# Router stage re-split into four chunks and woven, with the token transposes, into the second-layer row products

A Trainium2 kernel in raw Bass, reviewed for correctness before it was run.

## The reference

~~~python
import numpy as np
import jax
import jax.numpy as jnp
def _softmax(x, axis=-1):
    return jax.nn.softmax(x, axis=axis)
def _gelu(x):
    return jax.nn.gelu(x, approximate=True)
def _silu(x):
    return jax.nn.silu(x)
def _sigmoid(x):
    return jax.nn.sigmoid(x)
def _layernorm(x, axis=-1, eps=1e-05):
    m = jnp.mean(x, axis=axis, keepdims=True)
    v = jnp.var(x, axis=axis, keepdims=True)
    return (x - m) / jnp.sqrt(v + eps)
def _scatter_add(tgt, idx, src, axis=0):
    return tgt.at[idx].add(src)
def _segment_sum(src, seg, n):
    return jax.ops.segment_sum(src, seg, n)
kernel_name = 'mk_gps_d1_gnn_r8_c28eea'
def setup_inputs(seed: int=0):
    np.random.seed(seed)
    _w = jnp.asarray
    def _rec_inputs():
        import jax
        import jax.numpy as jnp
        _gk = jax.random.key(seed)
        x = -8.776e-05 + 1 * jax.random.normal(jax.random.fold_in(_gk, 1), (1250, 1024), jnp.float32)
        src = jax.random.randint(jax.random.fold_in(_gk, 2), (40000,), 0, 1250, jnp.int32)
        dst = jax.random.randint(jax.random.fold_in(_gk, 3), (40000,), 0, 1250, jnp.int32)
        _o = jnp.argsort(dst, stable=True)
        src = src[_o]
        dst = dst[_o]
        return (x, src, dst)
    x, src, dst = _rec_inputs()
    def _L0_gnn_setup():
        import math
        import jax, jax.numpy as jnp
        import numpy as np
        N_NODES = 625
        N_EDGES = 20000
        D_IN = 1024
        D_OUT = 1024
        BN_EPS = 1e-05
        def _positional_encoding(n, d):
            pos = jnp.arange(n, dtype=jnp.float32)[:, None]
            div = jnp.exp(jnp.arange(0, d, 2, dtype=jnp.float32) * (-math.log(10000.0) / d))
            ang = pos * div
            pe = jnp.stack([jnp.sin(ang), jnp.cos(ang)], axis=-1).reshape(n, d)
            return pe
        def _gcn_conv(x, W, b, src, dst, dinv):
            xw = x @ W
            norm = (dinv[src] * dinv[dst])[:, None]
            agg = jax.ops.segment_sum(xw[src] * norm, dst, num_segments=x.shape[0])
            agg = agg + xw * (dinv * dinv)[:, None]
            return agg + b
        key = jax.random.key(seed)
        ks = jax.random.split(key, 8)
        x = jax.random.normal(ks[0], (N_NODES, D_IN), dtype=jnp.float32)
        src = jax.random.randint(ks[1], (N_EDGES,), 0, N_NODES, dtype=jnp.int32)
        dst = jax.random.randint(ks[2], (N_EDGES,), 0, N_NODES, dtype=jnp.int32)
        s1 = 1.0 / math.sqrt(D_IN)
        s2 = 1.0 / math.sqrt(D_OUT)
        W1 = jax.random.uniform(ks[3], (D_IN, D_OUT), jnp.float32, -s1, s1)
        b1 = jnp.zeros((D_OUT,), jnp.float32)
        gamma = jnp.ones((D_OUT,), jnp.float32)
        beta = jnp.zeros((D_OUT,), jnp.float32)
        W2 = jax.random.uniform(ks[4], (D_OUT, D_OUT), jnp.float32, -s2, s2)
        b2 = jnp.zeros((D_OUT,), jnp.float32)
        return {'x': x, 'src': src, 'dst': dst, 'W1': W1, 'b1': b1, 'gamma': gamma, 'beta': beta, 'W2': W2, 'b2': b2}
    _L0_gnn_all = _L0_gnn_setup()
    _L0_gnn_in = {k: v for k, v in _L0_gnn_all.items() if k in ('W1', 'b1', 'gamma', 'beta', 'W2', 'b2')}
    del _L0_gnn_all
    def _L0_mix_setup():
        import jax, jax.numpy as jnp
        import numpy as np
        B, S, D = (4, 512, 1024)
        H, DH, F = (16, 64, 256)
        EPS = 1e-08
        key = jax.random.key(seed)
        ks = jax.random.split(key, 7)
        return {'hidden_states': jax.random.normal(ks[0], (B, S, D), dtype=jnp.float32), 'Wq': jax.random.normal(ks[1], (D, D), dtype=jnp.float32) / np.sqrt(D), 'Wk': jax.random.normal(ks[2], (D, D), dtype=jnp.float32) / np.sqrt(D), 'Wv': jax.random.normal(ks[3], (D, D), dtype=jnp.float32) / np.sqrt(D), 'proj': jax.random.normal(ks[4], (DH, F), dtype=jnp.float32) / np.sqrt(DH), 'Wo': jax.random.normal(ks[5], (D, D), dtype=jnp.float32) / np.sqrt(D), 'bo': jnp.zeros((D,), dtype=jnp.float32)}
    _L0_mix_all = _L0_mix_setup()
    _L0_mix_in = {k: v for k, v in _L0_mix_all.items() if k in ('Wq', 'Wk', 'Wv', 'proj', 'Wo', 'bo')}
    del _L0_mix_all
    def _L0_ffn_setup():
        import jax, jax.numpy as jnp
        import numpy as np
        B, T, C = (4, 256, 1024)
        E, F, K = (8, 256, 2)
        key = jax.random.key(seed)
        k0, k1, k2, k3 = jax.random.split(key, 4)
        s = lambda d: 1.0 / np.sqrt(d)
        x = jax.random.normal(k0, (B, T, C), dtype=jnp.float32)
        Wr = jax.random.normal(k1, (E, C), dtype=jnp.float32) * s(C)
        W1 = jax.random.normal(k2, (E, 2 * F, C), dtype=jnp.float32) * s(C)
        W2 = jax.random.normal(k3, (E, C, F), dtype=jnp.float32) * s(F)
        return {'x': x, 'Wr': Wr, 'W1': W1, 'W2': W2}
    _L0_ffn_all = _L0_ffn_setup()
    _L0_ffn_in = {k: v for k, v in _L0_ffn_all.items() if k in ('Wr', 'W1', 'W2')}
    del _L0_ffn_all
    return {'x': x, 'src': src, 'dst': dst, 'L0_gnn_W1': _L0_gnn_in['W1'], 'L0_gnn_b1': _L0_gnn_in['b1'], 'L0_gnn_gamma': _L0_gnn_in['gamma'], 'L0_gnn_beta': _L0_gnn_in['beta'], 'L0_gnn_W2': _L0_gnn_in['W2'], 'L0_gnn_b2': _L0_gnn_in['b2'], 'L0_mix_Wq': _L0_mix_in['Wq'], 'L0_mix_Wk': _L0_mix_in['Wk'], 'L0_mix_Wv': _L0_mix_in['Wv'], 'L0_mix_proj': _L0_mix_in['proj'], 'L0_mix_Wo': _L0_mix_in['Wo'], 'L0_mix_bo': _L0_mix_in['bo'], 'L0_ffn_Wr': _L0_ffn_in['Wr'], 'L0_ffn_W1': _L0_ffn_in['W1'], 'L0_ffn_W2': _L0_ffn_in['W2']}
def reference(x, src, dst, L0_gnn_W1, L0_gnn_b1, L0_gnn_gamma, L0_gnn_beta, L0_gnn_W2, L0_gnn_b2, L0_mix_Wq, L0_mix_Wk, L0_mix_Wv, L0_mix_proj, L0_mix_Wo, L0_mix_bo, L0_ffn_Wr, L0_ffn_W1, L0_ffn_W2):
    import jax
    import jax.numpy as jnp
    def _L0_gnn_ref(x, src, dst, W1, b1, gamma, beta, W2, b2):
        import math
        import jax, jax.numpy as jnp
        import numpy as np
        N_NODES = 625
        N_EDGES = 20000
        D_IN = 1024
        D_OUT = 1024
        BN_EPS = 1e-05
        def _positional_encoding(n, d):
            pos = jnp.arange(n, dtype=jnp.float32)[:, None]
            div = jnp.exp(jnp.arange(0, d, 2, dtype=jnp.float32) * (-math.log(10000.0) / d))
            ang = pos * div
            pe = jnp.stack([jnp.sin(ang), jnp.cos(ang)], axis=-1).reshape(n, d)
            return pe
        def _gcn_conv(x, W, b, src, dst, dinv):
            xw = x @ W
            norm = (dinv[src] * dinv[dst])[:, None]
            agg = jax.ops.segment_sum(xw[src] * norm, dst, num_segments=x.shape[0])
            agg = agg + xw * (dinv * dinv)[:, None]
            return agg + b
        n = x.shape[0]
        x = x + _positional_encoding(n, x.shape[1])
        deg = jax.ops.segment_sum(jnp.ones_like(dst, dtype=x.dtype), dst, num_segments=n) + 1.0
        dinv = deg ** (-0.5)
        h = _gcn_conv(x, W1, b1, src, dst, dinv)
        mu = h.mean(axis=0)
        var = h.var(axis=0)
        h = (h - mu) * jax.lax.rsqrt(var + BN_EPS) * gamma + beta
        h = jax.nn.relu(h)
        h = _gcn_conv(h, W2, b2, src, dst, dinv)
        return jax.nn.relu(h)
    def _L0_mix_ref(hidden_states, Wq, Wk, Wv, proj, Wo, bo):
        import jax, jax.numpy as jnp
        import numpy as np
        B, S, D = (4, 512, 1024)
        H, DH, F = (16, 64, 256)
        EPS = 1e-08
        b, s, _ = hidden_states.shape
        def heads(x):
            return x.reshape(b, s, H, DH).transpose(0, 2, 1, 3)
        q = heads(hidden_states @ Wq)
        k = heads(hidden_states @ Wk)
        v = heads(hidden_states @ Wv)
        q_prime = jax.nn.relu(q @ proj)
        k_prime = jax.nn.relu(k @ proj)
        kv = jnp.einsum('bhsf,bhsd->bhfd', k_prime, v)
        attn = jnp.einsum('bhsf,bhfd->bhsd', q_prime, kv)
        norm = jnp.einsum('bhsf,bhf->bhs', q_prime, k_prime.sum(axis=2))[..., None]
        attn = attn / (norm + EPS)
        attn = attn.transpose(0, 2, 1, 3).reshape(b, s, D)
        return attn @ Wo + bo
    def _L0_ffn_ref(x, Wr, W1, W2):
        import jax, jax.numpy as jnp
        import numpy as np
        B, T, C = (4, 256, 1024)
        E, F, K = (8, 256, 2)
        Bb, Tt, Cc = x.shape
        flat = x.reshape(-1, Cc)
        N = flat.shape[0]
        logits = flat @ Wr.T
        weights, ids = jax.lax.top_k(logits, K)
        weights = jax.nn.softmax(weights, axis=-1)
        rows = jnp.arange(N)[:, None]
        router_weights = jnp.zeros((N, E), dtype=flat.dtype).at[rows, ids].add(weights)
        h = jnp.einsum('nc,efc->nef', flat, W1)
        val, gate = (h[..., :F], h[..., F:])
        act = val * jax.nn.silu(gate)
        expert_outputs = jnp.einsum('nef,ecf->nec', act, W2)
        out = jnp.einsum('nec,ne->nc', expert_outputs, router_weights)
        return out.reshape(Bb, Tt, Cc)
    xn = _layernorm(x, axis=-1)
    x = x + _L0_gnn_ref(xn, src, dst, L0_gnn_W1, L0_gnn_b1, L0_gnn_gamma, L0_gnn_beta, L0_gnn_W2, L0_gnn_b2) + _L0_mix_ref(xn[None], L0_mix_Wq, L0_mix_Wk, L0_mix_Wv, L0_mix_proj, L0_mix_Wo, L0_mix_bo)[0]
    x = x + _L0_ffn_ref(_layernorm(x, axis=-1)[None], L0_ffn_Wr, L0_ffn_W1, L0_ffn_W2)[0]
    return x
_drawn_inputs = setup_inputs
def setup_inputs(seed=0):
    import zlib
    import numpy as np
    out = dict(_drawn_inputs(seed))
    spreads = {'L0_gnn_b1': (0.0, 0.1),
     'L0_gnn_gamma': (1.0, 0.2),
     'L0_gnn_beta': (0.0, 0.1),
     'L0_gnn_b2': (0.0, 0.1),
     'L0_mix_bo': (0.0, 0.1)}
    factors = {}
    for name, (base, spread) in spreads.items():
        noise = np.random.default_rng([zlib.crc32(name.encode()), seed]).standard_normal(out[name].shape)
        drawn = base * np.exp(spread * noise) if base else spread * noise
        out[name] = jnp.asarray(drawn.astype(out[name].dtype))
    for name, factor in factors.items():
        out[name] = (out[name] * factor).astype(out[name].dtype)
    return out
~~~

## The kernel before

This version passed the check below.

Parts that the change does not touch are left out, as marked.

~~~python
from contextlib import ExitStack
import numpy as np
import concourse.bass as bass
from concourse import mybir
F32 = mybir.dt.float32
F32R = mybir.dt.float32r
BF16 = mybir.dt.bfloat16
F16 = mybir.dt.float16
I16 = mybir.dt.int16
I32 = mybir.dt.int32
U32 = mybir.dt.uint32
ALU = mybir.AluOpType
ACT = mybir.ActivationFunctionType
AX = mybir.AxisListType
N, D = 1250, 1024
T = 125
NT = N // T
ROWS = (slice(0, 112), slice(112, T))
LAND = 16 * len(ROWS)
KD = D // 128
CW = 418
NP = 3 * CW
NE = 40000
CH = 125
NCH = NE // CH
GC = 4
NG = NCH // GC
SPAN = 24
KW = NT * SPAN
NPD = 1280
KEY_STEP = 2048
ROUND_OFF = 12582912.0
HEADS, DH, FEAT = 16, 64, 256
PAIRS = HEADS // 2
EXP, FF = 8, 256
BN_EPS, LN_EPS, ATT_EPS = 1e-5, 1e-5, 1e-8
COMBOS = ((0, 0), (0, 1), (1, 0))
def slab_steps():
    s = []
    for p in range(PAIRS):
        s += [("K", p), ("Q", p)]
    s += [("O", f) for f in range(KD)]
    s += [("H", 1, f) for f in range(KD)] + [("H", 2, f) for f in range(KD)]
    return s
SLABS = slab_steps()
SLAB = {k: n for n, k in enumerate(SLABS)}
ROWS_AT = SLAB[("H", 2, 0)]
CHUNKS = ((0, 4), (4, 7), (7, 10))
LAST = len(CHUNKS) - 1
def groups_within():
    share = {("V", 1): 1, ("V", 2): 2, ("V", 3): 2, ("K", 0): 4, ("Q", 0): 4}
    for i in range(4, NT):
        share[("V", i)] = 3
    for p in range(1, PAIRS):
        share[("K", p)], share[("Q", p)] = 6, 1
    within, g = {}, 0
    for key in [("V", i) for i in range(NT)] + SLABS:
        n = share.get(key, 0)
        within[key] = list(range(g, g + n))
        g += n
    assert g == NG
    return within
WITHIN = groups_within()
LN_TILES = ((0, 1), (1, 2), (2, 4), (4, 6), (6, 8), (8, 10))
PARTS = {0: (), 1: (5,), 4: (3, 4, 6, 7), 6: (2, 3, 5, 6)}
V_PARTS = {1: (7,), 2: (5, 7), 3: (2, 5, 7)}
NDX = 4
def steps():
    def with_split(key, then=[], copied=4):
        n = SLAB[key] + 1
        split = [("P", n)] if n < len(SLABS) else []
        inside = WITHIN[key][:4]
        pieces = [("EO", g) for g in inside]
        o = (pieces + split if key == ("K", 0) else split + pieces) + [("E", g) for g in inside[:copied]] + then
        o += [("E", g) for g in inside[copied:]] + [key]
        return o + [("EO", g) for g in WITHIN[key][4:]]
    ln = lambda *tiles: [("LN", i) for i in tiles]
    wv = lambda *kts: [("WV", kt) for kt in kts]
    o = ln(0) + [("LNS", 0), ("LNB", 0)] + wv(0) + [("XT", 0)] + wv(1, 2, 3) + ln(1) + [("LNS", 1)] + wv(4)
    o += [("LNB", 1)] + wv(5, 6, 7)
    for i in range(NT):
        g, behind = WITHIN[("V", i)], WITHIN.get(("V", i + 1), [])
        o += [("EO", n) for n in g[2:]] + [("E", n) for n in g[:1]]
        o += [("XT", i + 1)] if i + 1 < NT else []
        o += [("E", n) for n in g[1:2]]
        if i == 0:
            o.append(("BASE",))
        if i % 2 == 0 and i + 2 < NT:
            o += ln(i + 2, i + 3) + [("LNS", i // 2 + 2)]
        ready = [("EO", n) for n in behind[:2]]
        o += (ready if i else []) + [("V", i)] + [("E", n) for n in g[2:]]
        if i + 2 < NT:
            o.append(("LNB", i + 2))
        o += {0: [("BASE2",)] + ready, 5: [("WR",)], 7: [("P", 0)], 8: [("MP",)]}.get(i, [])
    o += with_split(("K", 0), [("XC",)]) + [("VL", 0)] + with_split(("Q", 0))
    for p in range(PAIRS):
        more = p + 1 < PAIRS
        o += [("KK", p, 0), ("KK", p, 1), ("KK", p, 2)]
        for i in range(3, NT):
            o += [("KV", p, i - 3), ("KK", p, i)] + {4: [("QE", p, 0)], 7: [("QE", p, 1)]}.get(i, [])
        o += [("KV", p, NT - 3), ("KV", p, NT - 2)] + ([("RH", p - 1)] if p else []) + [("QP", p, 0, 0), ("KV", p, NT - 1), ("KC", p),
              ("QP", p, 0, 1), ("S", p)]
        if not more:
            o += [("QP", p, 1, 0), ("QP", p, 1, 1), ("AT", p, 0), ("AT", p, 1), ("RC", p), ("RH", p)]
            continue
        o += with_split(("K", p + 1), [("VL", p + 1)])
        behind = WITHIN[("K", p + 1)][4:]
# ... lines 108 to 110 left out
    for f in range(KD):
        if f == KD - 1:
            o += [("DT",), ("ZP", 1, 0)]
        then = {3: [("RP", 0), ("RP", 1)], 4: [("RP", 2)], 6: [("DG",)]}.get(f, [])
        o += with_split(("O", f), then + ([("OT", f - 1)] if f else []))
        if f == 0:
            o.append(("XD",))
        if f == 1:
            o += [("X",), ("RL",)]
    for layer in (1, 2):
        for t in range(KD):
            if layer == 1 and t == 0:
                o.append(("OT", KD - 1))
            if t + 1 < KD:
                o.append(("ZP", layer, t + 1))
            if layer == 2 and t >= KD - 2:
                o.append(("P", ROWS_AT + t - KD + 4))
            if layer == 2 and t == KD - 1:
                o += [("P", ROWS_AT + 4), ("P", ROWS_AT + 5)]
            o.append(("Z", layer, t))
            if layer == 2 and t == 0:
                o.append(("HT", KD - 1))
            if layer == 2 and t == 1:
                o.append(("P", ROWS_AT + 1))
        for f in range(KD if layer == 1 else 0):
            o += with_split(("H", layer, f))
            if f == 4:
                o.append(("ZP", 2, 0))
            if f:
                o.append(("HT", f - 1))
    o += [("P", ROWS_AT + 6), ("P", ROWS_AT + 7)]
    for i in range(NT):
        if i == 6:
            o += [("RT", 0), ("RK", 0)]
        if i == 7:
            o += [("PX", 0), ("RW", 0), ("SL", 0)]
        if i == 9:
            o += [("RT", 1), ("RK", 1)]
        o.append(("N", i))
        if i:
            o.append(("FT", i - 1))
        o += [("LN2", i), ("FL", i)]
        if i == 5:
            o.append(("R", 0))
        if i == 8:
            o.append(("R", 1))
    o += [("PX", 1), ("RW", 1), ("SL", 1), ("FT", NT - 1), ("R", LAST), ("RT", LAST), ("RK", LAST), ("PX", LAST),
          ("RW", LAST), ("SL", LAST)]
    return o
ORDER = steps()
INNER = {("XT", i) for i in range(1, NT)} | {("AT", p, 1) for p in range(PAIRS - 1)}
AMID = {6: ("RT", 0), 7: ("PX", 0), 9: ("RT", 1)}
PSUM_KINDS = {"DG", "DT", "Z", "H", "HT", "XT", "V", "K", "Q", "KK", "QP", "AT",
              "O", "OT", "N", "FT", "R", "RT", "PX"}
ACT_KINDS = PSUM_KINDS - {"OT", "PX", "DG", "DT", "Q", "N"} | {"P", "ZP", "KC", "S", "RH", "LNB", "MP", "RP", "QE", "WV", "VL"}
DVE_KINDS = {"ZP", "Z", "P", "XT", "WV", "VL", "K", "QE", "KK", "S", "QP", "RC", "RH", "OT", "N", "DG", "DT",
             "FL", "FT", "RK", "RW", "SL", "MP", "RP"}
def numbered(kinds, order=ORDER):
    return {k: n + 1 for n, k in enumerate(k for k in order if k[0] in kinds)}
FULL = numbered(PSUM_KINDS)
ACTED = numbered(ACT_KINDS)
DVED = numbered(DVE_KINDS)
def places_of():
    place, before, last, turn = {}, {}, {}, 0
    for k in ORDER:
        if k[0] not in PSUM_KINDS:
            continue
        if k[0] == "KK":
            place[k] = turn
            before[k] = last.get(turn) if k[2] == 0 else before[("KK", k[1], 0)] if k[2] < 3 else ("KK", k[1], k[2] - 3)
            last[turn] = k
            continue
        if k[0] == "OT" or k in INNER:
            place[k] = 1 - turn
        elif k[0] in ("R", "RT"):
            place[k] = 2 + (k[0] == "RT")
        elif k[0] == "PX":
            place[k] = 3
        else:
            place[k] = turn
            turn = 1 - turn
        before[k] = last.get(place[k])
        last[place[k]] = k
    return place, before
SLOT, BEFORE = places_of()
RT_ = 105
NRT = 4
CAP = NRT * RT_
ROUNDS = -(-N // CAP)
LIST = ROUNDS * CAP
HALVES = FF // 128
WS = 2 * HALVES
NFL = 2
NWS = EXP * WS
# ... lines 205 to 219 left out
ROUND = round_steps()
WIDE = numbered({"XE", "OUT"}, ROUND)
NARROW = numbered({"GA", "VA"}, ROUND)
R_FULL = numbered({"XE", "OUT", "GA", "VA"}, ROUND)
R_ACT = numbered({"WP", "W2P", "XE", "GA", "VA", "OUT"}, ROUND)
R_DVE = numbered({"WP", "W2P", "XE", "VA"}, ROUND)
WIDE_KEYS, NARROW_KEYS = list(WIDE), list(NARROW)
def build(nc, x, src_cols, dst_cols, dst_groups, slabs, wv, w1, w2, wr, proj, feat_rows, consts, turns, tie,
          iota, keys, eye, pe, blank, before, list_blank, tokens, expert_at, b2_rows, out):
    ctx = ExitStack()
    with ctx:
        sem = lambda name: ctx.enter_context(nc.semaphore(name))
        small = lambda name, shape, dt=F32: ctx.enter_context(nc.sbuf_tensor(name, shape, dt))
# ... lines 233 to 254 left out
        BIG = 2 * KD * NP * 4
# ... lines 256 to 259 left out
        R = BIG + 24576
# ... lines 261 to 295 left out
        XS = R + 50176
# ... lines 297 to 299 left out
        ZT = XS + 30720
# ... lines 301 to 364 left out
        slot = [ctx.enter_context(nc.psum_tensor(f"slot{s}", [128, 1536], F32)) for s in range(2)]
        kvb = ctx.enter_context(nc.psum_tensor("kvb", [128, 512], F32))
        lsb = ctx.enter_context(nc.psum_tensor("lsb", [128, 512], F32))
# ... lines 368 to 371 left out
        xn_d = nc.dram_tensor("xn_d", [N, D], F32, kind="Internal").ap()
        v_d = nc.dram_tensor("v_d", [N, D], F32, kind="Internal").ap()
        h_d = nc.dram_tensor("h_d", [KD, T, NT * 128], F32, kind="Internal").ap()
        adj_d = nc.dram_tensor("adj_d", [T, NPD, NT], F32, kind="Internal").ap()
        mix_d = nc.dram_tensor("mix_d", [N, D], F32, kind="Internal").ap()
        at_d = nc.dram_tensor("at_d", [KD, 2, 128, NP], F32, kind="Internal").ap()
        list_d = nc.dram_tensor("list_d", [EXP * LIST, 2], F32, kind="Internal").ap()
        flat_d = nc.dram_tensor("flat_d", [N + CAP, D], F32, kind="Internal").ap()
# ... lines 380 to 491 left out
        def _(sp):
# ... lines 493 to 540 left out
            def load_att(t):
                for q in range(2):
                    sp.dma_start(big[q][:, t, :].bitcast(F32), at_d[t, q]).then_inc(at_landed[t], 16)
            def load_ws(m):
                sp.dma_start(ws_raw[m % 4][:, :], w1[m]).then_inc(ws_landed[m % 4], 16)
            def load_w2(e):
                sp.dma_start(w2_raw[:, :, :].rearrange("p a c -> p (a c)"), w2[e]).then_inc(w2_landed, 16)
            for k in ORDER:
# ... lines 549 to 552 left out
                elif k[0] == "XT":
                    i = k[1]
                    if i + NDX < NT:
                        sp.wait_ge(psum_full, FULL[k])
                        sp.wait_ge(xn_stored[i % NDX], LAND * (i // NDX + 1))
                        load_x(i + NDX)
# ... lines 559 to 610 left out
                elif k == ("QE", PAIRS - 1, 1):
                    sp.wait_ge(psum_full, FULL[("Q", PAIRS - 1)])
                    sp.wait_ge(att_stored, 32 * (PAIRS - 2))
                    for t in range(3):
# ... lines 615 to 631 left out
                elif k == ("N", 0):
                    sp.wait_ge(psum_full, FULL[("Z", 2, KD - 1)])
                    sp.wait_ge(dve_done, DVED[("Z", 2, KD - 1)])
                    sp.wait_ge(mix_stored[0], LAND * (KD - 1))
# ... lines 636 to 643 left out
                elif k[0] == "FL":
# ... lines 645 to 649 left out
                    if j + 2 < NT:
                        load_xm(j + 2)
            sp.wait_ge(psum_full, FULL[("N", NT - 1)])
            for m in range(4):
                load_ws(m)
# ... lines 655 to 678 left out
        def _(pool):
# ... lines 680 to 682 left out
            pool.memset(wr_p[0][:, :].bitcast(F32), 0.0)
            pool.memset(wr_p[1][:, :].bitcast(F32), 0.0).then_inc(wr_zeroed, 1)
            for q in range(2):
                pool.memset(big[q][:, :, N:NP].bitcast(F32), 0.0).then_inc(memset_done, 1)
            pool.wait_ge(x_landed[NDX - 1], LAND)
            pool.dma_start(adj_d.rearrange("p d j -> (p d j)").rearrange("(a b) -> a b", a=128), eye).then_inc(eye_in, 16)
            pool.wait_ge(bases_ready, 1)
            pool.wait_ge(eye_in, 16)
            for g in range(NG):
                if g == WITHIN[("Q", 0)][0]:
                    pool.wait_ge(psum_full, FULL[("V", NT - 1)])
                    for q in range(2):
                        pool.memset(v_p[q][:, :, 64:128].bitcast(F32), 1.0 - q).then_inc(v_ones, 1)
# ... lines 696 to 758 left out
        def _(act):
            links = [0]
            def link(ins):
                links[0] += 1
                ins.then_inc(achain, 1)
                act.wait_ge(achain, links[0])
            def done(k, ins, free=True):
                ins.then_inc(act_done, 1)
            copy = lambda o, i, **kw: act.activation(o, i, ACT.Copy, **kw)
            for k in ORDER:
# ... lines 769 to 771 left out
                if kind in PSUM_KINDS:
                    u, s = FULL[k], SLOT[k]
                    ps = sums[s]
                    if kind not in ("Z", "DG", "DT"):
                        act.wait_ge(psum_full, u)
                elif kind == "QE":
                    ps = sums[SLOT[("Q", k[1])]]
                    act.wait_ge(psum_full, FULL[("Q", k[1])])
                if kind == "LNS":
                    a, b = LN_TILES[k[1]]
# ... lines 782 to 787 left out
                elif kind == "LNB":
                    i = k[1]
                    act.wait_ge(rstd_ready, 1 + [a <= i < b for a, b in LN_TILES].index(True))
                    x_ = dx[i % NDX][:, :]
                    act.activation(x_, x_, ACT.Identity, bias=nmean[:, i:i + 1],
# ... lines 793 to 824 left out
                elif kind == "O":
                    f = k[1]
                    act.wait_ge(*((psum_full, FULL[("OT", f - 1)]) if f else (rows_in, 16)))
                    act.activation(chunks(mixt[:, :]), cols(ps), ACT.Identity, bias=boc[:, f:f + 1]
                                   ).then_inc(act_done, 1)
                elif kind == "ZP":
                    _, layer, t = k
                    act.wait_ge(xs_scaled, (layer - 1) * KD + t + 1)
                    if t >= 2:
                        act.wait_ge(psum_full, FULL[("Z", layer, t - 2)])
                    if layer == 1 and t == 1:
                        act.wait_ge(mix_stored[0], LAND * (KD - 1))
                    copy(xs_p[t % 2][0][:, :, :], xs_raw[t % 2][:, :, :]).then_inc(act_done, 1)
                elif kind == "Z":
                    _, layer, t = k
                    act.wait_ge(z_scaled, (layer - 1) * KD + t + 1)
                    copy(big[0][:, t, :], ztmp[t % 2][:, :]).then_inc(act_done, 1)
                elif kind == "P":
                    n = k[1]
# ... lines 844 to 847 left out
                    if part >= 2:
                        act.wait_ge(psum_full, FULL[("Z", 2, KD - 2 if part < 4 else KD - 1)]) if part > 2 else None
                        copy(rows_p[part][0], slab_raw[n % 2][:, :]).then_inc(act_done, 1)
                        continue
                    if n:
                        act.wait_ge(psum_full, FULL[SLABS[n - 2] if n >= 2 else ("V", NT - 1)])
                    copy(slab_p[n % 2][0][:, :, :], slab_raw[n % 2][:, :].rearrange("p (k c) -> p k c", c=128)
                         ).then_inc(act_done, 1)
# ... lines 856 to 869 left out
                elif kind in ("XT", "FT"):
                    i = k[1]
                    copy(big[0][:, :, T * i:T * i + T], blocks(ps, KD, T, 128)).then_inc(act_done, 1)
                elif kind == "V":
                    i = k[1]
# ... lines 875 to 920 left out
                elif kind == "RH":
                    p = k[1]
                    act.wait_ge(dve_done, DVED[("RC", p)])
                    hi = att_p[0][:, :] if p < PAIRS - 1 else big[0][:, p, :]
                    copy(hi, num[:, :]).then_inc(act_done, 1)
                elif kind == "LN2":
                    i = k[1]
# ... lines 928 to 930 left out
                elif kind == "R":
                    a, b = CHUNKS[k[1]]
                    if k[1]:
                        act.wait_ge(psum_full, FULL[("RT", k[1] - 1)])
                    pad = (T * (b - a)) % 2
                    copy(lgt[:, 0:T * (b - a)], ps[:2 * EXP, pad:pad + T * (b - a)]).then_inc(act_done, 1)
# ... lines 937 to 996 left out
        def _(dve):
# ... lines 998 to 1090 left out
            for k in ORDER:
# ... lines 1092 to 1133 left out
                elif kind == "XC":
                    dve.wait_ge(psum_full, FULL[("V", NT - 1)])
                    count_items()
                elif kind == "XD":
# ... lines 1138 to 1145 left out
                elif kind == "DG":
                    dve.wait_ge(psum_full, u)
                    ts(chunks(ztmp[0][:, :]), cols(ps), 1.0, ALU.max).then_inc(deg_ready, 1)
                    dve.wait_ge(deg_sqrt, 1)
# ... lines 1150 to 1155 left out
                elif kind == "DT":
                    dve.wait_ge(psum_full, u)
                    deg, root = nw[:T, 0:NT], nw[:T, NT:2 * NT]
                    dve.tensor_copy(deg, ps[:T, 0:16 * NT:16]).then_inc(node_degs, 1)
# ... lines 1160 to 1177 left out
                elif kind == "Z":
                    _, layer, t = k
                    dve.wait_ge(psum_full, u)
                    dve.wait_ge(dve_done, DVED[("DG",)])
                    if layer == 1 and t == 1:
# ... lines 1183 to 1187 left out
                elif kind == "P":
                    n = k[1]
                    dve.wait_ge(act_done, ACTED[k])
                    if n >= ROWS_AT + 2:
                        hi, lo = rows_p[n - ROWS_AT]
                        tt(lo, slab_raw[n % 2][:, :], hi.bitcast(F32), ALU.subtract).then_inc(dve_done, 1)
                        continue
                    tt(slab_p[n % 2][1][:, :, :].rearrange("p k c -> p (k c)"), slab_raw[n % 2][:, :],
# ... lines 1196 to 1214 left out
                elif kind in ("XT", "FT"):
                    i = k[1]
                    dve.wait_ge(act_done, ACTED[k])
                    tt(big[1][:, :, T * i:T * i + T], blocks(ps, KD, T, 128),
                       big[0][:, :, T * i:T * i + T].bitcast(F32), ALU.subtract).then_inc(dve_done, 1)
                elif kind == "WV":
                    hi, lo = wv_p[k[1]]
                    dve.wait_ge(act_done, ACTED[k])
                    tt(lo, wv_raw[k[1]][:, :], hi.bitcast(F32), ALU.subtract).then_inc(dve_done, 1)
                elif kind == "VL":
                    dve.wait_ge(act_done, ACTED[k])
# ... lines 1226 to 1258 left out
                elif kind == "AT":
                    if k == ("AT", PAIRS - 1, 1):
                        dve.wait_ge(psum_full, u)
                        dve.wait_ge(att_stored, 32 * k[1])
                        ts(chunks(nrm[64:128, :]), cols(ps)[0:64], ATT_EPS, ALU.add).then_inc(nrm_made, 1)
# ... lines 1264 to 1270 left out
                elif kind == "RH":
# ... lines 1272 to 1275 left out
                    hi, lo = (att_p[q][:, :] if p < PAIRS - 1 else big[q][:, p, :] for q in range(2))
                    tt(lo, num[:, :], hi.bitcast(F32), ALU.subtract).then_inc(dve_done, 1)
                elif kind == "OT":
                    f = k[1]
                    dve.wait_ge(psum_full, u)
                    if 0 < f < KD - 1:
                        dve.wait_ge(mix_stored[0], LAND * f)
                    dve.tensor_copy(mixn[f // (KD - 1)][:, :, :], blocks(ps, NT, 128, T)).then_inc(dve_done, 1)
                elif kind == "N":
# ... lines 1285 to 1290 left out
                    if i == 0:
                        dve.wait_ge(b2_landed, LAND)
                    dve.wait_ge(psum_full, u)
                    tt(a_, ps[:T, 0:D], b2b[:, :], ALU.add).then_inc(dve_done, 1)
                    dve.wait_ge(dve_done, DVED[k])
# ... lines 1296 to 1308 left out
                elif kind == "FL":
                    j = k[1]
                    if j >= NFL:
                        dve.wait_ge(psum_full, FULL[("FT", j - NFL)])
                        dve.wait_ge(flat_stored[j % NFL], LAND * (j // NFL))
                    ts(flat[j % NFL][:, :], acc[j % 2][:, :], l2mv[:, 2 * j:2 * j + 1], ALU.subtract,
                       rstd[:, j:j + 1], ALU.mult).then_inc(dve_done, 1)
                elif kind in ("RK", "RW", "SL"):
# ... lines 1317 to 1321 left out
                    if kind == "RK":
                        dve.wait_ge(act_done, ACTED[("RT", c)])
                        dve.wait_ge(const_in, 16 * 2)
                        two = lg2[:, :].rearrange("p (j e) -> p j e", e=2 * EXP)[:, a:b, :]
# ... lines 1326 to 1338 left out
                    elif kind == "RW":
                        dve.wait_ge(dve_done, DVED[("RK", c)])
                        dve.wait_ge(lists_in, 16 * 3)
                        rt = rtmp[:, a:b, :]
# ... lines 1343 to 1352 left out
                    else:
                        dve.wait_ge(psum_full, FULL[("PX", c)])
                        dve.wait_ge(dve_done, DVED[("RW", c)])
                        at_ = spot[:, a:b, :]
                        link(tt(at_, kvb[:T, 128:128 + EXP * n].rearrange("p (j e) -> p j e", e=EXP),
# ... lines 1358 to 1413 left out
        def _(ten):
            def free_slot(k):
                before = BEFORE[k]
                if before:
                    if before[0] == "H" and before[1] == 1:
                        ten.wait_ge(h_biased, before[2] + 1)
                    elif before[0] == "DG":
                        ten.wait_ge(deg_ready, 1)
                    elif before[0] == "Q":
                        ten.wait_ge(dve_done, DVED[("QE", before[1], 1)])
                    elif before == ("AT", PAIRS - 1, 1):
                        ten.wait_ge(act_done, ACTED[before])
                        ten.wait_ge(nrm_made, 1)
                    elif before[0] == "PX":
                        ten.wait_ge(dve_done, DVED[("SL", before[1])])
                    elif before[0] in LAST_READER_DVE:
                        if before[0] == "Z":
                            ten.wait_ge(z_scaled, (before[1] - 1) * KD + before[2] + 1)
                        else:
                            ten.wait_ge(dve_done, DVED[before])
                    else:
                        ten.wait_ge(act_done, ACTED[before])
            def group_product(g):
                ten.wait_ge(e_made, g + 1)
                if g >= 2:
                    ten.wait_ge(e_copied, g - 1)
                for j in range(GC):
                    mm = ten.matmul(group_sum[g % 2], oh_src[g % 2][:, j, 0:T],
                                    oh_key[g % 2][:, j, :], start=(j == 0), stop=(j == GC - 1), skip_group_check=True)
                mm.then_inc(e_full, 1)
            def logit_transposes(k):
                a, b = CHUNKS[k[1]]
                ten.wait_ge(act_done, ACTED[("R", k[1])])
                free_slot(k)
                for j in range(b - a):
                    mm = ten.transpose(kvb[:T, 2 * EXP * j:2 * EXP * j + 2 * EXP], lgt[:, T * j:T * j + T],
                                       ident[:2 * EXP, :2 * EXP])
                mm.then_inc(psum_full, 1)
            def prefix_products(k):
                c = k[1]
                a, b = CHUNKS[c]
                to = kvb[:T, 128:128 + EXP * (b - a)]
                ten.wait_ge(lists_in, 16 * 3)
                free_slot(k)
                if c:
                    ten.wait_ge(dve_done, DVED[("RK", c - 1)])
                    for j in range(a):
                        ten.matmul(to.rearrange("p (j e) -> p j e", e=EXP), before_t[:, T:],
                                   sel[:, EXP * j:EXP * j + EXP].unsqueeze(1).to_broadcast([T, b - a, EXP]),
                                   start=(j == 0), stop=False, skip_group_check=True)
                        if c == LAST:
                            ten.matmul(kvb[:T, 384:384 + EXP], before_t[:, T:], sel[:, EXP * j:EXP * j + EXP],
                                       start=False, stop=False, skip_group_check=True)
                ten.wait_ge(dve_done, DVED[("RK", c)])
                mm = ten.matmul(to, before_t[:, 0:T], sel[:, EXP * a:EXP * b], start=(c == 0), stop=False,
                                skip_group_check=True)
                if c == LAST:
                    for j in range(a, b):
                        ten.matmul(kvb[:T, 384:384 + EXP], before_t[:, T:], sel[:, EXP * j:EXP * j + EXP],
                                   start=False, stop=(j == b - 1), skip_group_check=True)
                for j in range(a, b - 1):
                    mm = ten.matmul(to[:, EXP * (j + 1 - a):].rearrange("p (j e) -> p j e", e=EXP), before_t[:, T:],
                                    sel[:, EXP * j:EXP * j + EXP].unsqueeze(1).to_broadcast([T, b - 1 - j, EXP]),
                                    start=False, stop=(j == b - 2), skip_group_check=True)
                mm.then_inc(psum_full, 1)
            def mix_transposes(f):
                free_slot(("OT", f))
                ps = sums[SLOT[("OT", f)]]
                ten.wait_ge(act_done, ACTED[("O", f)])
                for j in range(NT):
                    mm = ten.transpose(ps[:T, 128 * j:128 * j + 128], mixt[:, T * j:T * j + T], ident[:, :])
                mm.then_inc(psum_full, 1)
            def token_transposes(k):
                i = k[1]
                free_slot(k)
                ps = sums[SLOT[k]]
                if k[0] == "XT":
                    src_t = dx[i % NDX]
                    ten.wait_ge(ident_in, 16)
                    ten.wait_ge(act_done, ACTED[("LNB", i)])
                else:
                    src_t = flat[i % NFL]
                    ten.wait_ge(dve_done, DVED[("FL", i)])
                for j in range(KD):
                    mm = ten.transpose(ps[:, 128 * j:128 * j + T], src_t[:, 128 * j:128 * j + 128], ident[:T, :T])
                mm.then_inc(psum_full, 1)
            def attention_product(k):
                p, h = k[1], k[2]
# ... lines 1502 to 1505 left out
                for f in range(2):
                    for c, (a, b) in enumerate(COMBOS):
                        for q in range(3):
                            mm = ten.matmul(ps[:, 512 * q:512 * q + CW], s_p[a][:, h, f, :],
                                            qp(b, p, h)[:, f, CW * q:CW * q + CW],
                                            start=(f == 0 and c == 0), stop=(f == 1 and c == 2))
                mm.then_inc(psum_full, 1)
            def value_tile(i, ps):
                ten.wait_ge(dve_done, DVED[("XT", i)])
                for kt in range(KD):
# ... lines 1516 to 1522 left out
                    if kt == KD - 1:
                        mm.then_inc(psum_full, 1)
                    for n, g in enumerate(WITHIN[("V", i)]):
                        if V_PARTS[len(WITHIN[("V", i)])][n] == kt:
# ... lines 1527 to 1529 left out
            def slab_product(k, ps):
# ... lines 1531 to 1534 left out
                for kt in range(KD):
# ... lines 1536 to 1550 left out
                    if kt == KD - 1:
                        mm.then_inc(psum_full, 1)
                    for i, g in enumerate(inside[:4]):
                        if PARTS[len(inside)][i] == kt:
# ... lines 1555 to 1557 left out
            for k in ORDER:
# ... lines 1559 to 1645 left out
                elif kind == "KV":
# ... lines 1647 to 1654 left out
                    for h in range(2):
                        for c, (a, b) in enumerate(COMBOS):
                            mm = ten.matmul(kvb[:, FEAT * h:FEAT * h + FEAT], v_p[a][:, i, 64 * h:64 * h + 128],
                                            kk_p[i % 3][b][:, FEAT * h:FEAT * h + FEAT],
                                            start=(i == 0 and h == 0 and c == 0), stop=(i == NT - 1),
                                            skip_group_check=True)
                    if i == NT - 1:
                        mm.then_inc(kv_full, 1)
                    continue
                elif kind == "S":
                    ten.wait_ge(act_done, ACTED[("KC", k[1])])
                    if k[1]:
                        ten.wait_ge(dve_done, DVED[("S", k[1] - 1)])
                    for q in range(4):
                        mm = ten.transpose(lsb[:, 128 * q:128 * q + 128], kvt[:, 128 * q:128 * q + 128], ident[:, :])
                    mm.then_inc(s_full, 1)
                    continue
                elif kind == "QP":
                    p, h, f = k[1:]
                    if h == 0 and f == 0:
                        ten.wait_ge(dve_done, DVED[("QE", p, 0)])
                    for c, part in enumerate((proj_h, proj_l[h])):
                        for q in range(3):
                            mm = ten.matmul(ps[:, 512 * q:512 * q + CW], part[:, 128 * f:128 * f + 128],
                                            q_s[h][:, CW * q:CW * q + CW], start=(c == 0), stop=(c == 1))
                elif kind == "N":
                    i = k[1]
                    if i == 0:
                        ten.wait_ge(dve_done, DVED[("Z", 2, KD - 2)])
                    for kt in range(KD):
                        if i == 0:
                            ten.wait_ge(dve_done, DVED[("P", ROWS_AT + kt)])
                        if i == 0 and kt == KD - 1:
                            ten.wait_ge(dve_done, DVED[("Z", 2, KD - 1)])
                        for c, (a, b) in enumerate(COMBOS):
                            for q in range(2):
                                mm = ten.matmul(ps[:T, 512 * q:512 * q + 512], big[b][:, kt, T * i:T * i + T],
                                                rows_p[kt][a][:, 512 * q:512 * q + 512],
                                                start=(kt == 0 and c == 0), stop=(kt == KD - 1 and c == 2))
                        if i in AMID and kt == 3:
                            (logit_transposes if AMID[i][0] == "RT" else prefix_products)(AMID[i])
                elif kind == "R":
                    a, b = CHUNKS[k[1]]
                    first = T * a - (T * (b - a)) % 2
                    for lo, hi in ((first, T * b),) if b < NT else ((first, T * (b - 1) - 1), (T * (b - 1) - 1, T * b)):
                        ten.wait_ge(dve_done, DVED[("FT", (hi - 1) // T)])
                        for kt in range(KD):
                            for q in range(2):
                                mm = ten.matmul(ps[:, lo - first:hi - first], wr_p[q][:, 2 * EXP * kt:2 * EXP * kt + 128],
                                                big[q][:, kt, lo:hi],
                                                start=(kt == 0 and q == 0), stop=(kt == KD - 1 and q == 1),
                                                skip_group_check=True)
                mm.then_inc(psum_full, 1)
            ten.wait_ge(rounds_ready, 1)
            ten.wait_ge(dve_done, DVED[("SL", LAST)])
            rounds = ten.value_load(rounds_n[0:1, 0:1], min_val=1, max_val=ROUNDS)
            with ten.Fori(0, rounds) as r:
                def dved(k):
                    ten.wait_ge(expert_dve, r * len(R_DVE) + R_DVE[k])
                def acted(k):
                    ten.wait_ge(expert_act, r * len(R_ACT) + R_ACT[k])
                def wide_free(k):
                    n = WIDE[k] - 1
                    if n >= 2:
                        before_ = WIDE_KEYS[n - 2]
                        (dved if before_[0] == "XE" else acted)(before_)
                def out_half(e, i, f):
                    to = wide[(WIDE[("OUT", e, i)] - 1) % 2]
                    for c, (a, b) in enumerate(COMBOS):
                        for q in range(2):
                            mm = ten.matmul(to[:RT_, 512 * q:512 * q + 512], a_p[a][:, f, RT_ * i:RT_ * i + RT_],
                                            w2_p[e % 2][b][:, f, 512 * q:512 * q + 512],
                                            start=(f == 0 and c == 0), stop=(f == 1 and c == 2))
                    return mm
                for k in ROUND:
                    kind = k[0]
                    if kind in ("XE", "OUT"):
                        ps = wide[(WIDE[k] - 1) % 2]
                        if kind == "XE" or k[2] != 1:
                            wide_free(k)
                    if kind == "XE":
                        e, i = k[1:]
# ... lines 1737 to 1774 left out
LAST_READER_DVE = {"DT", "Z", "XT", "FT", "K", "Q", "KK", "QP", "OT", "N", "PX"}
# ... lines 1776 to 1780 left out
def kernel(x, src, dst, L0_gnn_W1, L0_gnn_b1, L0_gnn_gamma, L0_gnn_beta, L0_gnn_W2, L0_gnn_b2,
# ... lines 1782 to 1798 left out
    arrays = {
# ... lines 1800 to 1810 left out
        "turns": np.tile(np.arange(NG, dtype=np.float32)[None], (128, 1)),
        "keys": np.tile((np.arange(NT)[None] * KEY_STEP + np.arange(SPAN)[:, None]).reshape(1, -1), (T, 1)
# ... lines 1813 to 1815 left out
        "tie": np.tile(np.tril(np.ones((EXP, EXP), np.float32), -1).reshape(1, -1), (T, 1)),
        "iota": np.tile(np.arange(N, dtype=np.float16)[None], (T, 1)),
        "pe": encoding().reshape(NT, T, KD, 128).transpose(2, 1, 0, 3).reshape(KD, T, NT * 128),
        "w1": w1,
        "b2_rows": np.tile(f(L0_gnn_b2).reshape(1, D), (T, 1)),
        "blank": np.zeros((CAP, D), np.float32),
        "before": np.concatenate([np.triu(np.ones((T, T)), 1), np.ones((T, T))], axis=1).astype(np.float16),
        "list_blank": np.stack([np.tile((N + np.arange(CAP)).astype(np.int32).view(np.float32)[None],
                                        (EXP * ROUNDS, 1)), np.zeros((EXP * ROUNDS, CAP), np.float32)], axis=2
                               ).reshape(EXP * ROUNDS, 2 * CAP),
        "tokens": np.stack([np.tile(np.arange(N, dtype=np.int32).reshape(NT, T).T[:, :, None], (1, 1, 2)
                                    ).view(np.float32), np.zeros((T, NT, 2), np.float32)], axis=3
                           ).reshape(T, NT * 4),
        "expert_at": np.tile(np.arange(EXP, dtype=np.float32)[None] * LIST, (T, 1)),
# ... lines 1830 to 1832 left out
    args = {k: nc.dram_tensor(k + "_dram", v.shape, mybir.dt.from_np(v.dtype), kind="ExternalInput").ap()
            for k, v in arrays.items()}
    out = nc.dram_tensor("out_dram", (N + CAP, D), F32, kind="ExternalOutput").ap()
# ... lines 1836 to 1839 left out
~~~

## The change

The change shortens the tail between the last graph-layer row product and the expert rounds. It splits the final routing chunk in two, so that the last chunk holds only one tile's logits, ranking and prefix counts. It issues each tile's feature transposes in the middle of the next row product, in the PSUM slot that the previous product has left. Router products, logit transposes and prefix products are placed at chosen contraction steps of the row products through `AMID`, and a `router_product` helper replaces the inline code.

~~~diff
--- before.py
+++ after.py
@@ -44,9 +44,9 @@
     return s
 SLABS = slab_steps()
 SLAB = {k: n for n, k in enumerate(SLABS)}
 ROWS_AT = SLAB[("H", 2, 0)]
-CHUNKS = ((0, 4), (4, 7), (7, 10))
+CHUNKS = ((0, 4), (4, 7), (7, 9), (9, 10))
 LAST = len(CHUNKS) - 1
 def groups_within():
     share = {("V", 1): 1, ("V", 2): 2, ("V", 3): 2, ("K", 0): 4, ("Q", 0): 4}
     for i in range(4, NT):
@@ -138,29 +138,26 @@
                 o.append(("ZP", 2, 0))
             if f:
                 o.append(("HT", f - 1))
     o += [("P", ROWS_AT + 6), ("P", ROWS_AT + 7)]
+    within = {6: [("RT", 0), ("RK", 0)], 7: [("PX", 0), ("RW", 0), ("SL", 0)], 8: [("RT", 1), ("RK", 1)],
+              9: [("PX", 1), ("RW", 1), ("SL", 1)]}
     for i in range(NT):
-        if i == 6:
-            o += [("RT", 0), ("RK", 0)]
-        if i == 7:
-            o += [("PX", 0), ("RW", 0), ("SL", 0)]
-        if i == 9:
-            o += [("RT", 1), ("RK", 1)]
-        o.append(("N", i))
+        o += within.get(i, [])
         if i:
             o.append(("FT", i - 1))
-        o += [("LN2", i), ("FL", i)]
-        if i == 5:
-            o.append(("R", 0))
-        if i == 8:
-            o.append(("R", 1))
-    o += [("PX", 1), ("RW", 1), ("SL", 1), ("FT", NT - 1), ("R", LAST), ("RT", LAST), ("RK", LAST), ("PX", LAST),
-          ("RW", LAST), ("SL", LAST)]
+        if i == NT - 1:
+            o.append(("R", 2))
+        o += [("N", i), ("LN2", i), ("FL", i)]
+        if i in (5, 7):
+            o.append(("R", (i - 5) // 2))
+    o += [("RT", 2), ("RK", 2), ("FT", NT - 1), ("PX", 2), ("RW", 2), ("SL", 2),
+          ("R", 3), ("RT", 3), ("RK", 3), ("PX", 3), ("RW", 3), ("SL", 3)]
     return o
 ORDER = steps()
 INNER = {("XT", i) for i in range(1, NT)} | {("AT", p, 1) for p in range(PAIRS - 1)}
-AMID = {6: ("RT", 0), 7: ("PX", 0), 9: ("RT", 1)}
+INNER |= {("FT", i) for i in range(NT - 1)}
+AMID = {(6, 3): ("RT", 0), (7, 3): ("PX", 0), (8, 1): ("RT", 1), (9, 1): ("PX", 1), (9, 6): ("R", 2)}
 PSUM_KINDS = {"DG", "DT", "Z", "H", "HT", "XT", "V", "K", "Q", "KK", "QP", "AT",
               "O", "OT", "N", "FT", "R", "RT", "PX"}
 ACT_KINDS = PSUM_KINDS - {"OT", "PX", "DG", "DT", "Q", "N"} | {"P", "ZP", "KC", "S", "RH", "LNB", "MP", "RP", "QE", "WV", "VL"}
 DVE_KINDS = {"ZP", "Z", "P", "XT", "WV", "VL", "K", "QE", "KK", "S", "QP", "RC", "RH", "OT", "N", "DG", "DT",
@@ -1440,8 +1437,20 @@
                 for j in range(GC):
                     mm = ten.matmul(group_sum[g % 2], oh_src[g % 2][:, j, 0:T],
                                     oh_key[g % 2][:, j, :], start=(j == 0), stop=(j == GC - 1), skip_group_check=True)
                 mm.then_inc(e_full, 1)
+            def router_product(k):
+                a, b = CHUNKS[k[1]]
+                free_slot(k)
+                ps = sums[SLOT[k]]
+                first = T * a - (T * (b - a)) % 2
+                ten.wait_ge(dve_done, DVED[("FT", b - 1)])
+                for kt in range(KD):
+                    for q in range(2):
+                        mm = ten.matmul(ps[:, 0:T * b - first], wr_p[q][:, 2 * EXP * kt:2 * EXP * kt + 128],
+                                        big[q][:, kt, first:T * b],
+                                        start=(kt == 0 and q == 0), stop=(kt == KD - 1 and q == 1))
+                mm.then_inc(psum_full, 1)
             def logit_transposes(k):
                 a, b = CHUNKS[k[1]]
                 ten.wait_ge(act_done, ACTED[("R", k[1])])
                 free_slot(k)
@@ -1690,21 +1699,19 @@
                             for q in range(2):
                                 mm = ten.matmul(ps[:T, 512 * q:512 * q + 512], big[b][:, kt, T * i:T * i + T],
                                                 rows_p[kt][a][:, 512 * q:512 * q + 512],
                                                 start=(kt == 0 and c == 0), stop=(kt == KD - 1 and c == 2))
-                        if i in AMID and kt == 3:
-                            (logit_transposes if AMID[i][0] == "RT" else prefix_products)(AMID[i])
+                        if kt == KD - 1:
+                            mm.then_inc(psum_full, 1)
+                        if (i, kt) in AMID:
+                            inner = AMID[i, kt]
+                            {"RT": logit_transposes, "PX": prefix_products, "R": router_product}[inner[0]](inner)
+                        if i and kt == 3:
+                            token_transposes(("FT", i - 1))
+                    continue
                 elif kind == "R":
-                    a, b = CHUNKS[k[1]]
-                    first = T * a - (T * (b - a)) % 2
-                    for lo, hi in ((first, T * b),) if b < NT else ((first, T * (b - 1) - 1), (T * (b - 1) - 1, T * b)):
-                        ten.wait_ge(dve_done, DVED[("FT", (hi - 1) // T)])
-                        for kt in range(KD):
-                            for q in range(2):
-                                mm = ten.matmul(ps[:, lo - first:hi - first], wr_p[q][:, 2 * EXP * kt:2 * EXP * kt + 128],
-                                                big[q][:, kt, lo:hi],
-                                                start=(kt == 0 and q == 0), stop=(kt == KD - 1 and q == 1),
-                                                skip_group_check=True)
+                    router_product(k)
+                    continue
                 mm.then_inc(psum_full, 1)
             ten.wait_ge(rounds_ready, 1)
             ten.wait_ge(dve_done, DVED[("SL", LAST)])
             rounds = ten.value_load(rounds_n[0:1, 0:1], min_val=1, max_val=ROUNDS)
~~~

## The check

The check is the build for the chip, then a run in the instruction-level simulator with its race detector on. The run must end, and the outputs must be finite and agree with the reference within bounds. The ways it can end:

A. it passes
B. a data race: two accesses to the same memory (SBUF, PSUM or DRAM) that nothing orders, a PSUM bank conflict among them
C. a semaphore race: a wait that different increments can meet, or an increment or clear that is not ordered with a wait and can change what the wait sees
D. deadlock or hang: instructions wait on each other for ever, whether the build finds the cycle, the simulator stops, or the run times out
E. NaN or inf turns up in an output or on the way
F. wrong values: finite, but they differ from the reference by more than the check allows
G. a read of memory that was never written or still holds another tile's data, or an access out of bounds
H. the build refuses the kernel: no space, an operand or instruction that the hardware rules do not allow, or a check of the builder such as low-precision accumulation
I. the chip stops the program with an error

## The review, before the run

**Order of `psum_full`.** The increments on PE must follow `ORDER`.
- i=6: `RT 0` and `FT 5` at kt 3, then `N 6`.
- i=7: `PX 0`, `FT 6`, `N 7`, then `R 1`.
- i=8: `RT 1` at kt 1, `FT 7` at kt 3, `N 8`.
- i=9: `PX 1` at kt 1, `FT 8` at kt 3, `R 2` at kt 6, `N 9` at kt 7.

`ORDER` lists the same sequence each time. `N` now increments at `kt == KD - 1` and then continues, so it counts once. The skip of inner keys is not shown; it presumably tests `AMID.values()`, which still holds keys.

**Slots.** Inner `FT i-1` takes `1 - turn`, the slot that `N i-1` used, while `N i` accumulates in the other. `free_slot` waits for `DVED[("N", i-1)]`. `N i+1` then waits for `DVED[("FT", i-1)]`. `FT 9` is not inner and follows `FT 8` in its slot. Safe.

**`big`.** `FT i-1` overwrites columns that only `N i-1` read, and `N i` reads its own 125 columns. ACT starts after a `psum_full` value beyond `N i-1`. Safe.

**Deadlock.** `R 2` inside `N 9` waits for DVE `FT 8`, which precedes DVE `N 9`. Before it DVE needs only `PX 1`, issued at kt 1. `RT 1` needs ACT `R 1`, whose product follows `N 7`. `RT 2`, `PX 2` and `R 3` wait only on earlier entries. No cycle found.

**Router widths.** The chunks need 500, 376, 250 and 126 columns, all even and within one bank. `first` for chunk 3 is 1124, which `FT 8` wrote. Each chunk is now a single group, so dropping `skip_group_check` is sound. `lgt` is reused after `psum_full` of the previous `RT`. Safe.

**Prefix products with a one-tile chunk.** This place deserves the least trust. `prefix_products` is unchanged, but the last chunk is now `(9, 10)`. For c=3, a=9, b=10, PE issues:
1. contributions of tiles 0 to 8 to `to` and to the totals at `kvb[:T, 384:384 + EXP]`;
2. `mm = ten.matmul(to, before_t[:, 0:T], ...)`;
3. the totals product for j=9, whose result is not assigned to `mm`;
4. `for j in range(a, b - 1)`, which is `range(9, 9)` and runs no trip.

`mm.then_inc(psum_full, 1)` therefore lands on step 2, one matmul before the final totals write. With `(7, 10)`, step 4 ran two trips, so `mm` followed every totals product. Chunks 0 to 2 still run step 4 at least once and write no totals.

DVE's `SL 3` waits for `FULL[("PX", c)]` and for `RW`, then reads `kvb[:T, 128:128 + EXP * n]`. The totals at 384 have to be read behind that same wait to form `rounds_n`. `PX 3` makes the last `psum_full` increment, so no later count covers step 3, and PE goes straight to `ten.wait_ge(rounds_ready, 1)`. `RW` depends on `RK`, not on step 3.

So the write of `kvb[:T, 384:392]` is unordered with DVE's read of it. It is also unordered with the read at 128:136, in the same bank and quadrants. The Trainium skill's page "PSUM — Partial Sum Buffer" puts the increment on the producing instruction and calls simultaneous access to one bank and quadrant by two engines a collision. In simulated time the values may well come out right, but a detector that follows ordering reports the pair.

The `to` group of chunk 3 also never gets `stop=True`. The skill says the last flag has no observable effect on hardware, and `skip_group_check` is set, so this matters less.

**Numerics and shapes.** The arithmetic is unchanged. Views with one tile, such as `to_broadcast([T, 1, EXP])`, are legal.

Chances: A 9%, B 77%, C 2%, D 4%, E 1%, F 3%, G 2%, H 2%, I 0%.

Forecast: B

## The result

The version failed with a data race.

~~~text
PsumBankConflict: PSUM bank conflict (core 0): DVE READ(kvb) and the earlier PE WRITE(kvb) both use PSUM bank 6, partitions 0-31, and nothing orders them: the earlier instruction is PE instruction #6335 and engine DVE is only synchronized with PE instructions through #6334. Two engines may not access one 2048-byte PSUM bank within the same 32-partition quadrant at the same time, reads included and whether or not their bytes overlap (here partitions 0-124 on PE and 0-124 on DVE): the bank is one single-ported RAM per partition and the hardware does not arbitrate. On trn2 the NEFF runs to completion and NRT reports TRAINIUM_NC_ERROR_TYPE_PSUM_COLLISION (NRT_EXEC_COMPLETED_WITH_ERR, code 1004), a colliding read can return corrupted data and a colliding Activation or DVE write is mostly dropped; measured for every pairing of a PE write, an Activation read or write and a DVE read or write in one block, clean across quadrants and across banks. Order the two with a semaphore wait, or put them on different banks. (neuron-cc's scheduler fences such pairs, in a pass concourse does not run; Tile serializes the accesses to each PSUM bank.)
Prior Instruction I-14699 :  PE Matmult out=[dt.float32@kvb_set+384:[[512, 125], [1, 8]]] in=[dt.float16@sel_200_set+72:[[80, 125], [1, 8]], dt.float16@before_t_236_set+125:[[250, 125], [1, 125]]] start_tensor_calc=False stop_tensor_calc=True tile_size=(128, 128) tile_position=(0, 0) 
Current Instruction I-7032 : DVE TensorTensor wait:S[dve_done]>=313 out=[dt.float32@spot_196_set+72:[[80, 125], [1, 8]]] in=[dt.float32@kvb_set+128:[[512, 125], [1, 8]], dt.float32@expert_no_202_set:[[8, 125], [1, 8]]] op=AluOpType.add  update:S[chain]++1
~~~

## The repair

A later version passed the same check. Against the failing version:

~~~diff
--- before.py
+++ after.py
@@ -1472,20 +1472,20 @@
                                    start=(j == 0), stop=False, skip_group_check=True)
                         if c == LAST:
                             ten.matmul(kvb[:T, 384:384 + EXP], before_t[:, T:], sel[:, EXP * j:EXP * j + EXP],
                                        start=False, stop=False, skip_group_check=True)
                 ten.wait_ge(dve_done, DVED[("RK", c)])
                 mm = ten.matmul(to, before_t[:, 0:T], sel[:, EXP * a:EXP * b], start=(c == 0), stop=False,
                                 skip_group_check=True)
                 if c == LAST:
                     for j in range(a, b):
-                        ten.matmul(kvb[:T, 384:384 + EXP], before_t[:, T:], sel[:, EXP * j:EXP * j + EXP],
-                                   start=False, stop=(j == b - 1), skip_group_check=True)
+                        mm = ten.matmul(kvb[:T, 384:384 + EXP], before_t[:, T:], sel[:, EXP * j:EXP * j + EXP],
+                                        start=False, stop=(j == b - 1), skip_group_check=True)
                 for j in range(a, b - 1):
                     mm = ten.matmul(to[:, EXP * (j + 1 - a):].rearrange("p (j e) -> p j e", e=EXP), before_t[:, T:],
                                     sel[:, EXP * j:EXP * j + EXP].unsqueeze(1).to_broadcast([T, b - 1 - j, EXP]),
                                     start=False, stop=(j == b - 2), skip_group_check=True)
                 mm.then_inc(psum_full, 1)
             def mix_transposes(f):
                 free_slot(("OT", f))
                 ps = sums[SLOT[("OT", f)]]
                 ten.wait_ge(act_done, ACTED[("O", f)])
~~~

## Why

The fault lies where the new chunk table meets `prefix_products`, which the change did not touch. The diff turns `CHUNKS` into `((0, 4), (4, 7), (7, 9), (9, 10))`, so the last chunk holds a single tile.

For that chunk, c = 3, a = 9 and b = 10. PE first issues the contributions of tiles 0 to 8, and then three pieces of code follow.

1. `mm = ten.matmul(to, before_t[:, 0:T], sel[:, EXP * a:EXP * b], ...)` binds `mm`.
2. Under `if c == LAST:` the loop over `range(9, 10)` runs once and writes `kvb[:T, 384:384 + EXP]`. Its result is bound to nothing.
3. `for j in range(a, b - 1)` is `range(9, 9)` and never runs.

`mm.then_inc(psum_full, 1)` then attaches the increment to item 1. The matmul of item 2 comes after it in PE order, and nothing later in the stage increments `psum_full` after it.

The tool's message agrees. The prior PE instruction writes `kvb_set+384`, reads `sel_200_set+72` (8 × 9, so tile 9) and `before_t_236_set+125` (`before_t[:, T:]`), and has `stop_tensor_calc=True` (`j == b - 1`). That is item 2. It is #6335, and DVE is synchronized only through #6334, which fits item 1 standing directly before it.

The current DVE instruction adds 8 columns at `kvb_set+128` and writes `spot_196_set+72`. That is the first read of `SL 3`, issued behind `dve.wait_ge(psum_full, FULL[("PX", c)])` and the wait on `RW`. The bytes at 128 and 384 do not overlap. The conflict is that both lie in PSUM bank 6, in the same quadrants.

Before the change the last chunk was `(7, 10)`. The final loop ran for j = 7 and 8 and rebound `mm` after the totals product, so the increment sat on the last matmul. The unbound totals product was harmless only because that loop was never empty.

The repair writes `mm = ten.matmul(kvb[:T, 384:384 + EXP], ...)`. For the one-tile last chunk the increment now sits on item 2. For any last chunk with more than one tile, the final loop still rebinds `mm`. For chunks that are not last, the totals branch does not run. The increment is thus always on the last matmul issued, so the missing order is really supplied and the check is not merely silenced. The second changed line in the repair is only the re-indented continuation.

The `to` group of the one-tile last chunk still never receives `stop=True`. The repair leaves that alone and the later version passed, so it played no part. The weaving of transposes and router products through `AMID` is likewise not involved.

The code that reads the totals at 384 is left out. The evidence therefore does not settle whether that read would also have been unordered, or whether it would have returned wrong totals.

## On a chip

It can do harm: the tool message and the Trainium skill's page "PSUM — Partial Sum Buffer" both say that a PE write and a VectorE read in one bank and quadrant at once raise a collision (status 1004), and that the read may return wrong data. Whether this 8-column matmul would still be writing when DVE's read starts on a given run is not shown.

## The review in hindsight

The review forecast B and named the faulting pair. The step that decided it was running the unchanged helper with the new numbers: "`range(9, 9)` and runs no trip", followed by asking which matmul `mm` was still bound to.

It then checked that no later `psum_full` increment could cover the totals product: "`PX 3` makes the last `psum_full` increment". It also did not stop at overlapping bytes. It added that the write is "also unordered with the read at 128:136, in the same bank and quadrants", and that is the pair the tool reported.

Its other pair, the read of the totals at 384, rested on inference from lines that are left out, and the run neither confirms nor refutes it.

## What to carry to other kernels

When a change alters a table of sizes, rerun every unchanged helper that loops over it with the new extreme values, above all those that make a loop empty. Where the completion increment of a run of matmuls hangs on a variable rebound along the way, check for each trip count that it names the last instruction issued. For PSUM, compare bank and 32-partition quadrant rather than bytes: another engine's late write to other columns of the same bank and quadrant still needs to be ordered with the read.
